# A change to a kernel

A Trainium2 kernel in raw Bass. Each change is traced through the code before it is run; then its result is given, and at the end why.

## The inputs

From the reference program:

~~~python
kernel_name = 'mk_lm_tower_d1_tok_ids512_r4_189e75'
~~~

The reference program's inputs, by name, type and shape:

~~~text
x: int32 [128, 128]
L0_tok_weight: float32 [12500, 128]
L0_tok_num_value: int32 [12500]
L0_tok_is_num: bool [12500]
L0_attn_Wq: float32 [128, 512]
L0_attn_Wkv: float32 [128, 1024]
L0_attn_scale: float32 [8]
L0_attn_mix_pre: float32 [8, 8]
L0_attn_mix_post: float32 [8, 8]
L0_attn_Wout: float32 [512, 128]
L0_attn_bout: float32 [128]
L0_ffn_Wr_sp: float32 [128, 8]
L0_ffn_br_sp: float32 [8]
L0_ffn_Wr_fq: float32 [128, 8]
L0_ffn_br_fq: float32 [8]
L0_ffn_Ws1: float32 [128, 512]
L0_ffn_bs1: float32 [512]
L0_ffn_Ws2: float32 [512, 128]
L0_ffn_bs2: float32 [128]
L0_ffn_W1_sp: float32 [8, 128, 512]
L0_ffn_b1_sp: float32 [8, 512]
L0_ffn_W2_sp: float32 [8, 512, 128]
L0_ffn_b2_sp: float32 [8, 128]
L0_ffn_W1_fq: float32 [8, 128, 512]
L0_ffn_b1_fq: float32 [8, 512]
L0_ffn_W2_fq: float32 [8, 512, 128]
L0_ffn_b2_fq: float32 [8, 128]
~~~

## The kernel

This version passes the check below. Parts that the changes do not touch are left out, as marked.

~~~python
from contextlib import ExitStack
import concourse.bass as bass
from concourse import mybir
F32 = mybir.dt.float32
F32R = mybir.dt.float32r
BF16 = mybir.dt.bfloat16
I32 = mybir.dt.int32
U8 = mybir.dt.uint8
ALU = mybir.AluOpType
ACT = mybir.ActivationFunctionType
X_AXIS = mybir.AxisListType.X
P = 128
VOCAB, D = 12500, 128
B, N = 128, 128
TILES = B * N // P
H, DH = 8, 64
HD = H * DH
HC = HD // P
E, FF = 8, 512
FC = FF // P
CAP = 1280
ROWS = E * CAP
BANKS = 2
RE = BANKS * E
# ... lines 25 to 31 left out
HEAD = 8
# ... lines 33 to 38 stand in the diff
BATCH = 8
LATE = TILES - 2 * BATCH
VR = VOCAB // P
REST = VOCAB - VR * P
VS = VR + 1
VC = 8
CHUNKS = -(-VS // VC)
def need(eng, sem, count, most=None):
    if isinstance(count, int):
        if most is not None:
            count = min(count, most)
        if count <= 0:
            return
    eng.wait_ge(sem, count)
def need_apart(eng, sem, count):
    need(eng, sem, count)
    if not isinstance(count, int):
        eng.nop(nofuse=True)
class Chain:
    def __init__(self, eng, sem):
        self.eng, self.sem, self.n, self.at = eng, sem, 0, None
    def inc(self, ins):
        self.n += 1
        ins.then_inc(self.sem, 1)
# ... lines 63 to 74 left out
        self.at = (i, first, per, self.n)
    def leave(self, rounds):
        _, _, per, before = self.at
        assert self.n - before == per, (self.n - before, per)
        self.n = before + per * rounds
        self.at = None
def pipelined(eng, step, body, first, last, lead, end, chain=None, per=0):
    for t in range(-lead, first * body):
        step(0, t)
    with eng.Fori(first, last) as i:
        if chain:
            chain.enter(i, first, per)
        for k in range(body):
            step(i, k)
        if chain:
            chain.leave(last - first)
    for t in range(last * body, end):
        step(0, t)
def build(nc, x, weight, num_value, is_num, Wq, Wkv, scale, mix_pre, mix_post, Wout, bout,
# ... lines 94 to 101 stand in the diff
        ident = keep("ident", [P, P])
        h_sb = keep("h_sb", [P, TILES * D])
# ... lines 104 to 117 stand in the diff
                    for n in ("M_hi", "M_lo", "N_hi", "N_lo")}
            masked = [s.enter_context(nc.sbuf_tensor(f"masked{k}", [P, H * N], F32)) for k in range(2)]
            off_diag = s.enter_context(nc.sbuf_tensor("off_diag", [P, N], I32))
# ... lines 121 to 133 stand in the diff
        self.wr, self.br_b, self.bout_b = sb("wr", [P, RE]), sb("br_b", [P, RE]), sb("bout_b", [P, D])
        self.tri = sb("tri", [P, P], BF16)
        self.ones = sb("ones", [P, P], BF16)
        self.rank, self.rank_i = sb("rank", [P, E]), sb("rank_i", [P, E], I32)
        self.chosen = sb("chosen", [P, (BATCH + 1) * RE], BF16)
# ... lines 139 to 144 stand in the diff
        self.w1_hi, self.w1_lo = sb(f"w1_hi{k}", [P, FF], F32R), sb(f"w1_lo{k}", [P, FF], F32R)
        self.b1_c, self.b2_b = sb(f"b1_{k}", [P, FC]), sb(f"b2_{k}", [P, D])
def load_expert(sp, weights, e, slot, sem):
    W1, b1, W2, b2 = weights
    if len(W1.shape) == 3:
        W1, b1, W2, b2 = (t[bass.ds(e, 1)] for t in weights)
        src = (W1.rearrange("o d f -> (o d) f"), b1.rearrange("o (c p) -> p (o c)", p=P),
               W2.rearrange("o (c p) d -> p (o c) d", p=P), b2.to_broadcast([P, D]))
    else:
        src = (W1, b1.rearrange("(c p) -> p c", p=P), W2.rearrange("(c p) d -> p c d", p=P),
               b2.rearrange("(o d) -> o d", o=1).to_broadcast([P, D]))
    for dst, one in zip((slot.w1[:, :], slot.b1_c[:, :], slot.w2[:, :, :], slot.b2_b[:, :]), src):
        sp.dma_start(dst, one, allow_slow_non_contiguous=True).then_inc(sem, 16)
def split_expert(nc, dve, slot, s_hi, s_lo, count):
    nc.vector.tensor_copy(slot.w1_hi[:, :], slot.w1[:, :]).then_inc(s_hi, 1)
    dve.wait_ge(s_hi, count)
    nc.vector.tensor_tensor(slot.w1_lo[:, :], slot.w1[:, :], slot.w1_hi[:, :].bitcast(F32), ALU.subtract).then_inc(s_lo, 1)
def setup(nc, x, weight, num_value, is_num, Wq, Wkv, scale, mix_pre, mix_post, Wout,
          bout, Wr_sp, br_sp, Wr_fq, br_fq, table, sent, ident, ids, mats, masked, off_diag, h_sb, zeros, C):
    CH = VC * D
    KR = 2 * VC
    def rows_of(c):
        return VC if c < CHUNKS - 1 else VS - VC * (CHUNKS - 1)
    def cols(c):
        return slice(c * CH, c * CH + rows_of(c) * D)
    with ExitStack() as s:
        def sb(name, shape, dt=F32):
            return s.enter_context(nc.sbuf_tensor(name, shape, dt))
        def pb(name, width):
            return s.enter_context(nc.psum_tensor(name, [P, width], F32))
        def sem(name):
            return s.enter_context(nc.semaphore(name))
# ... lines 177 to 180 left out
        part = sb("part", [P, 4, VS])
# ... lines 182 to 209 left out
        S = {n: sem("s_" + n) for n in names}
# ... lines 211 to 213 left out
        block = s.enter_context(nc.Block())
# ... lines 215 to 217 left out
        def _(pool):
# ... lines 219 to 256 left out
            for c in range(CHUNKS):
# ... lines 258 to 265 left out
                if c == 0:
# ... lines 267 to 270 left out
                    link.inc(nc.gpsimd.iota(C.rank_i[:, :], [[-1, E]], base=E, channel_multiplier=0))
                    made["rank_i"] = link.n
                if c == 1:
# ... lines 274 to 280 stand in the diff
            sp.dma_start(isn[:, 0:VR], is_num[0:P * VR].rearrange("(p r) -> p r", p=P)).then_inc(S["num"], 16)
# ... lines 282 to 284 left out
            sp.dma_start(h_sb[:, cols(0)], w_main[:, cols(0)]).then_inc(s_row[0], 16)
            for dst, src in ((wq[:, :], Wq), (wkv[:, :], Wkv),
# ... lines 287 to 289 left out
                sp.dma_start(dst, src, allow_slow_non_contiguous=True).then_inc(S["weights"], 16)
# ... lines 291 to 421 left out
        def _(dve):
# ... lines 423 to 476 left out
            dve.wait_ge(S["hi"], 1)
            link.inc(nc.vector.tensor_tensor(mats["M_lo"][:, :], ps_m[:, :], mats["M_hi"][:, :].bitcast(F32), ALU.subtract))
            for half, src in enumerate((ps_t, ps_c)):
                at = slice(half * 512, (half + 1) * 512)
                dve.wait_ge(S["hi"], 2 + half)
                link.inc(nc.vector.tensor_tensor(mats["N_lo"][:, at], src[:, :], mats["N_hi"][:, at].bitcast(F32), ALU.subtract))
            link.wait()
def send(nc, sent, x2, to_row, t, b, sem):
# ... lines 485 to 493 stand in the diff
    with ExitStack() as s:
        def sb(name, shape, dt=F32):
            return s.enter_context(nc.sbuf_tensor(name, shape, dt))
        def pb(name, cols):
            return s.enter_context(nc.psum_tensor(name, [P, cols], F32))
        def sem(name):
            return s.enter_context(nc.semaphore(name))
# ... lines 501 to 504 left out
        xT_hi = sb("xT_hi", [P, 4, 2 * N], F32R)
        xT_lo = sb("xT_lo", [P, 4, 2 * N], F32R)
        w_hi = [sb(f"w_hi{k}", [P, 2, H, N], F32R) for k in range(2)]
        w_lo = [sb(f"w_lo{k}", [P, 2, H, N], F32R) for k in range(2)]
# ... lines 509 to 527 left out
        slot = sb("slot", [P, BATCH * BANKS])
# ... lines 529 to 532 left out
        ps_x = pb("ps_x", 512)
        ps_o = pb("ps_o", 512)
# ... lines 535 to 542 left out
        S = {n: sem("a_" + n) for n in names}
        s_got = [sem(f"a_got{k}") for k in range(8)]
        s_sent = [sem(f"a_sent{k}") for k in range(8)]
        block = s.enter_context(nc.Block())
        def live(i, k):
            return not isinstance(i, int) or 0 <= BODY * i + k < TILES
        def tile(i, k):
            return i * BODY + k
        def group(i, k):
            return i * (BODY // 2) + k // 2
# ... lines 553 to 563 left out
        def _(sp):
            load_expert(sp, bank, 0, first, first.loaded)
            W1, b1, W2, _ = shared
            for dst, src in ((ws1[:, :], W1), (ws2[:, :, :], W2.rearrange("(c p) d -> p c d", p=P)),
                             (bs1_c[:, :], b1.rearrange("(c p) -> p c", p=P))):
                sp.dma_start(dst, src, allow_slow_non_contiguous=True).then_inc(S["head_w"], 16)
            for b in range(BANKS):
# ... lines 571 to 577 stand in the diff
            def step(i, k):
                j = k % 4
                if live(i, k - 2):
                    need(pool, S["rtot"], tile(i, k - 1))
                    need(pool, S["turned"], tile(i, k - 3))
                    nc.gpsimd.tensor_tensor(prob[k % 2][:, :].rearrange("p (g j) -> p g j", g=H),
                                            expd[k % 2][:, :].rearrange("p (g j) -> p g j", g=H),
                                            rtotal[k % 2][:, :].unsqueeze(2).to_broadcast([P, H, N]),
                                            ALU.mult).then_inc(S["normed"], 1)
# ... lines 587 to 628 left out
        def _(pe):
            def step(i, k):
# ... lines 631 to 697 left out
                if live(i, k - 3):
# ... lines 699 to 702 left out
                    for n, (lhs, rhs) in enumerate(((hi, "N_hi"), (hi, "N_lo"), (lo, "N_hi"))):
                        for half in range(2):
                            mm = nc.tensor.matmul(ps_ut[:, half * 512:(half + 1) * 512], lhs,
                                                  mats[rhs][:, half * 512:(half + 1) * 512], start=(n == 0), stop=(n == 2))
                    mm.then_inc(S["u_made"], 1)
                if j == 2 and live(i, k - 10):
# ... lines 709 to 715 stand in the diff
                        pe.wait_ge(S["head_made"], n + 1)
# ... lines 717 to 721 left out
                        mm.then_inc(S["head_turned"], 1)
# ... lines 723 to 768 left out
                    need(act, S["turned"], tile(i, k - 2))
# ... lines 770 to 775 left out
                        need(act, S["scored"], tile(i, 2 * m) - 2)
# ... lines 777 to 805 left out
        def _(dve):
# ... lines 807 to 811 left out
            def step(i, k):
# ... lines 813 to 830 left out
                    need(dve, S["scored"], tile(i, k + 1))
# ... lines 832 to 841 left out
                if live(i, 2 * (k // 2 + 1)):
                    m = k // 2 + 1
                    for q in (2 * (k % 2), 2 * (k % 2) + 1):
                        need(dve, S["w_hi"], group(i, 2 * m) * 4 + q + 1)
                        dst, hi = (w[m % 2][:, :, 2 * q:2 * q + 2, :].rearrange("p b g j -> p g b j") for w in (w_lo, w_hi))
                        nc.vector.tensor_tensor(dst, ps_w[q % 2][:, :].rearrange("p (g b j) -> p g b j", g=2, b=2),
                                                hi.bitcast(F32), ALU.subtract).then_inc(S["w_lo"], 1)
                next(route, None)
                if j in (1, 2) and live(i, k - 8 - (j == 1)):
# ... lines 851 to 854 left out
                    for b in range(2):
# ... lines 856 to 865 stand in the diff
                        link.inc(nc.vector.tensor_copy(n2[:, :, 1], rstd[a][:, 4:8]))
# ... lines 867 to 897 left out
                    nc.vector.tensor_tensor(xT_lo[:, c, :], ps_x[:, 0:2 * N], xT_hi[:, c, :].bitcast(F32), ALU.subtract).then_inc(S["xlo"], 1)
# ... lines 899 to 938 left out
            def router(i, k):
# ... lines 940 to 971 left out
                if at == 3:
# ... lines 973 to 983 left out
                    link.inc(nc.vector.tensor_copy(slots[:, bass.ds(c, BATCH * BANKS)], slot[:, :]))
# ... lines 985 to 1109 stand in the diff
                        nc.tensor.matmul(ps_h[c][:, f, :], hi, xT_hi[c][:, :], start=True, stop=False)
                        nc.tensor.matmul(ps_h[c][:, f, :], lo, xT_hi[c][:, :], start=False, stop=False)
                        mm = nc.tensor.matmul(ps_h[c][:, f, :], hi, xT_lo[c][:, :], start=False, stop=True)
                    mm.then_inc(S["up"], 1)
                if live(i, k - 1):
                    c, w = (k - 1) % 2, side(k - 1)
                    need(pe, S["gelu"], group(i, k))
                    need(pe, S["out"], group(i, k) - 2)
                    for b in range(2):
                        for f in range(FC):
# ... lines 1120 to 1125 stand in the diff
            def step(i, k):
                if live(i, k + 1):
                    c = (k + 1) % 2
                    need(act, S["turned"], group(i, k) + 2)
                    need(act, S["up"], group(i, k))
                    nc.scalar.activation(xT_hi[c][:, :], ps_x[c][:, 0:G], ACT.Copy).then_inc(S["xhi"], 1)
                if live(i, k):
                    c = k % 2
# ... lines 1134 to 1155 stand in the diff
                if live(i, k + 1):
# ... lines 1157 to 1240 stand in the diff
        "L0_ffn_b1_sp", "L0_ffn_W2_sp", "L0_ffn_b2_sp", "L0_ffn_W1_fq", "L0_ffn_b1_fq", "L0_ffn_W2_fq", "L0_ffn_b2_fq"]
# ... lines 1242 to 1255 left out
~~~

## The check

Each version is built for the chip and then run in the instruction-level simulator with its race detector on. The run must end, and the outputs must be finite and agree with the reference within bounds. A version can fail by a data race, a semaphore race, a deadlock, NaN or inf, wrong values, a read of memory that it has not written, or a refusal by the build. The simulator fills memory that was never written with NaN and refuses most reads of bytes that still belong to an earlier tile. The race detector takes semaphore waits and drains, with what follows from them, as order. Queue order serves between TensorE's matmuls and transposes, except in the row-tile case below; on another engine it does not order a compute instruction's write after an earlier compute instruction's read, whatever the distance. It also counts as data races, when nothing orders them, two engines on one PSUM bank and 32-partition quadrant, reads included; two matmuls from different row tiles of one tiling mode into one bank and quadrant; and two Pool instructions in which different Q7 cores both read or both write the same 16 partitions, the cores being counted from each operand's start partition. A wait on an engine's compute instruction covers its earlier compute instructions. Most reads of SBUF or PSUM bytes last written under another tensor's name are refused, padding included.

## Change 1, to the kernel above

~~~diff
--- before.py
+++ after.py
@@ -33,6 +33,9 @@
 ZERO_ROWS = 10
 FILLS = ROWS // P // ZERO_ROWS
 DROPPED = 1 << 20
+WIDE = D + 4
+CLEAR_ROWS = 8
+CLEARS = B * N // P // CLEAR_ROWS
 GROUP = 2 * P
 EACH = CAP // GROUP
 RING = EACH
@@ -94,8 +97,8 @@
           Wr_sp, br_sp, Wr_fq, br_fq, Ws1, bs1, Ws2, bs2,
           W1_sp, b1_sp, W2_sp, b2_sp, W1_fq, b1_fq, W2_fq, b2_fq, out):
     table = nc.dram_tensor("table", (VOCAB, D), F32).ap()
-    sent = [nc.dram_tensor(f"sent_{b}", (ROWS, D), F32).ap() for b in ("sp", "fq")]
-    answered = [nc.dram_tensor(f"answered_{b}", (ROWS, D), F32).ap() for b in ("sp", "fq")]
+    sent = [nc.dram_tensor(f"sent_{b}", (ROWS, WIDE), F32).ap() for b in ("sp", "fq")]
+    answers = [nc.dram_tensor(f"answers_{b}", (B * N, D), F32).ap() for b in ("sp", "fq")]
     with ExitStack() as whole:
         def keep(name, shape, dt=F32):
             return whole.enter_context(nc.sbuf_tensor(name, shape, dt))
@@ -104,14 +107,16 @@
         ids = keep("ids", [P, B], I32)
         slots = keep("slots", [P, TILES * BANKS], I32)
         gates = keep("gates", [P, TILES * BANKS])
-        x2 = [keep(f"x2_{k}", [P, D]) for k in range(16)]
+        x2 = keep("x2", [P, 16, WIDE])
         to_row = [keep(f"to_row{k}", [P, BATCH * BANKS], I32) for k in range(2)]
         norm2 = keep("norm2", [P, TILES * 2])
+        s_scattered = [whole.enter_context(nc.semaphore(f"scattered{k}")) for k in range(RING)]
+        s_cleared = whole.enter_context(nc.semaphore("s_cleared"))
         banks = ((W1_sp, b1_sp, W2_sp, b2_sp), (W1_fq, b1_fq, W2_fq, b2_fq), (Ws1, bs1, Ws2, bs2))
         first = ExpertSlot(keep, 0)
         first.loaded, first.s_hi, first.s_lo = (whole.enter_context(nc.semaphore(n)) for n in ("w_loaded", "w_hi", "w_lo"))
         with ExitStack() as s:
-            zeros = s.enter_context(nc.sbuf_tensor("zeros", [P, ZERO_ROWS * D], F32))
+            zeros = s.enter_context(nc.sbuf_tensor("zeros", [P, ZERO_ROWS, WIDE], F32))
             s_zeroed = s.enter_context(nc.semaphore("s_zeroed"))
             C = RouterConstants(lambda n, shape, dt=F32: s.enter_context(nc.sbuf_tensor(n, shape, dt)))
             mats = {n: s.enter_context(nc.sbuf_tensor(n, [P, H * D], F32R))
@@ -121,13 +126,11 @@
             setup(nc, x, weight, num_value, is_num, Wq, Wkv, scale, mix_pre, mix_post, Wout,
                   bout, Wr_sp, br_sp, Wr_fq, br_fq, table, sent, ident, ids, mats, masked, off_diag, h_sb, zeros, C)
             attention(nc, banks[0], banks[2], first, C, table, sent, ident, h_sb, ids, slots,
-                      gates, norm2, x2, to_row, mats, masked, off_diag, zeros, s_zeroed)
-        acc = keep("acc", [P, TILES * D])
-        rows = [keep(f"rows{k}", [P, 2, D]) for k in range(RING)]
-        s_in = [whole.enter_context(nc.semaphore(f"in{k}")) for k in range(RING)]
-        for which in range(3):
-            feed_forward(nc, which, banks, first, bs2, sent, x2, to_row, answered, ident, h_sb, slots, gates, norm2, acc,
-                         rows, s_in, out.rearrange("b n d -> (b n) d"))
+                      gates, norm2, x2, to_row, mats, masked, off_diag, zeros, s_zeroed, answers, s_cleared)
+        res = [keep(f"res{k}", [P, 2, D]) for k in range(RING)]
+        tokens = [keep(f"tokens{k}", [P, 2], I32) for k in range(RING)]
+        experts(nc, banks, first, sent, x2, to_row, answers, ident, res, tokens, s_scattered, s_cleared)
+        shared_ffn(nc, first, answers, ident, h_sb, gates, norm2, res, s_scattered, out.rearrange("b n d -> (b n) d"))
 class RouterConstants:
     def __init__(self, sb):
         self.power, self.var = sb("power", [P, 8]), sb("var", [P, 8])
@@ -139,6 +142,7 @@
         self.carry = sb("carry", [P, RE])
         self.mv1 = [sb(f"mv1_{k}", [P, 4, 2]) for k in range(2)]
         self.mv2 = [sb(f"mv2_{k}", [P, 4, 2]) for k in range(2)]
+        self.token_i, self.token = sb("token_i", [P, TILES], I32), sb("token", [P, TILES])
 class ExpertSlot:
     def __init__(self, sb, k):
         self.w1, self.w2 = sb(f"w1_{k}", [P, FF]), sb(f"w2_{k}", [P, FC, D])
@@ -274,7 +278,10 @@
                     link.wait()
                     link.inc(nc.gpsimd.affine_select(out=C.tri[:, :], in_=C.tri[:, :], compare_op=ALU.is_ge, fill=0.0,
                                                      base=0, pattern=[[1, P]], channel_multiplier=-1))
-            link(nc.gpsimd.memset(zeros[:, :], 0.0))
+            link.inc(nc.gpsimd.iota(C.token_i[:, :], [[P, TILES]], base=0, channel_multiplier=1))
+            link(nc.gpsimd.memset(zeros[:, :, :], 0.0))
+            link.inc(nc.gpsimd.tensor_copy(C.token[:, :], C.token_i[:, :]))
+            link(nc.gpsimd.memset(zeros[:, :, D], float(DROPPED)))
         @block.sync
         def _(sp):
             sp.dma_start(num_i[:, 0:VR], num_value[0:P * VR].rearrange("(p r) -> p r", p=P)).then_inc(S["num"], 16)
@@ -485,9 +492,9 @@
     c = (t % BATCH) * BANKS + b
     nc.gpsimd.indirect_dma_start(
         sent[b], bass.IndirectOffsetOnAxis(ap=to_row[(t // BATCH) % 2][:, c:c + 1], axis=0),
-        x2[t % 16][:, :], None, bounds_check=ROWS - 1, oob_is_err=False).then_inc(sem, 16)
+        x2[:, t % 16, :], None, bounds_check=ROWS - 1, oob_is_err=False).then_inc(sem, 16)
 def attention(nc, bank, shared, first, C, table, sent, ident, h_sb, ids, slots, gates, norm2,
-              x2, to_row, mats, masked, off_diag, zeros, s_zeroed):
+              x2, to_row, mats, masked, off_diag, zeros, s_zeroed, answers, s_cleared):
     BODY, FIRST, LAST, LEAD, END = 16, 2, 7, 12, TILES + 20
     GROUPS, QUADS = TILES // 2, TILES // 4
     LOGIT_COL, CUM_COL = D, D + BATCH * RE
@@ -571,7 +578,12 @@
                 z_t = sent[b].rearrange("(p n r) d -> n p (r d)", p=P, r=ZERO_ROWS)
                 for n in range(FILLS):
                     sp.wait_ge(S["scored"], b * FILLS + n + 1)
-                    sp.dma_start(z_t[n], zeros[:, :]).then_inc(s_zeroed, 16)
+                    sp.dma_start(z_t[n], zeros[:, :, :].rearrange("p r d -> p (r d)")).then_inc(s_zeroed, 16)
+            for b in range(BANKS):
+                a_t = answers[b].rearrange("(p n r) d -> n p r d", p=P, r=CLEAR_ROWS)
+                for n in range(CLEARS):
+                    sp.wait_ge(S["scored"], BANKS * FILLS + 2 * (b * CLEARS + n + 1))
+                    sp.dma_start(a_t[n], zeros[:, 0:CLEAR_ROWS, 0:D]).then_inc(s_cleared, 16)
         @block.gpsimd
         def _(pool):
             link = Chain(pool, S["pchain"])
@@ -709,7 +721,7 @@
                     need(pe, S["x2"], group(i, k - 10) + 2)
                     need(pe, S["xlo"], group(i, k + 2) + 1, GROUPS)
                     for b in range(4):
-                        mm = nc.tensor.transpose(ps_x[:, b * N:(b + 1) * N], x2[(k - 10 + b) % 16][:, :], ident[:, :])
+                        mm = nc.tensor.transpose(ps_x[:, b * N:(b + 1) * N], x2[:, (k - 10 + b) % 16, 0:D], ident[:, :])
                     mm.then_inc(S["x2_turned"], 1)
                 for n in head_stages(i, k):
                     if n < HEAD:
@@ -856,10 +868,12 @@
                         t = t0 + b
                         a = ((t // 4) % 2, t % 4)
                         mean, rs = mv2[a[0]][:, a[1], 0:1], rstd[a[0]][:, 4 + a[1]:5 + a[1]]
-                        ins = nc.vector.tensor_scalar(x2[t % 16][:, :], h_sb[:, bass.ds(tile(i, t) * D, D)], mean, rs,
+                        ins = nc.vector.tensor_scalar(x2[:, t % 16, 0:D], h_sb[:, bass.ds(tile(i, t) * D, D)], mean, rs,
                                                       ALU.subtract, ALU.mult)
                     ins.then_inc(S["x2"], 1)
                     if j == 2:
+                        q0 = (k - 10) % 16
+                        link.inc(nc.vector.tensor_copy(x2[:, q0:q0 + 4, D], C.token[:, bass.ds(tile(i, k - 10), 4)]))
                         n2 = norm2[:, bass.ds(tile(i, k - 10) * 2, 8)].rearrange("p (t c) -> p t c", c=2)
                         a = ((k - 10) // 4) % 2
                         link.inc(nc.vector.tensor_copy(n2[:, :, 0], mv2[a][:, :, 0]))
@@ -985,125 +999,92 @@
                     nc.vector.tensor_tensor(to_row[((k - 19) // BATCH) % 2][:, :], slot[:, :], over[:, :], ALU.add).then_inc(S["routed"], 1)
             pipelined(dve, step, BODY, FIRST, LAST, LEAD, END, link, VCHAIN)
             link.wait()
-def feed_forward(nc, which, banks, first, bs2, sent, x2, to_row, answered, ident, h_sb, slots, gates, norm2, acc,
-                 rows, s_in, out):
-    routed = which < 2
-    name = ("sp", "fq", "sh")[which]
+def experts(nc, banks, first, sent, x2, to_row, answers, ident, res, tokens, s_scattered, s_cleared):
     G = GROUP
-    GROUPS = EACH * E if routed else B * N // G - HEAD
-    BODY, FIRST, LAST = (2 * EACH, 1, GROUPS // (2 * EACH) - 1) if routed else (4, 1, GROUPS // 4 - 1)
-    PER = BODY * TILES // GROUPS if routed else 2 * BODY
+    GROUPS = EACH * E
+    ALL = BANKS * GROUPS
+    BODY = 2 * EACH
+    PAIRS = ALL // BODY
+    LOOPS = ((1, E // 2 - 1), (E // 2 + 1, PAIRS - 1))
     LOADS = 64
-    BEFORE = which * E
-    INDICES = 4 if which == 2 else 2
+    LATES = TILES - LATE
+    LATE_AT = (*range(BODY), *range(3 * BODY, 3 * BODY + LATES - BODY))
     with ExitStack() as s:
         def sb(n, shape, dt=F32):
-            return s.enter_context(nc.sbuf_tensor(f"{name}_{n}", shape, dt))
+            return s.enter_context(nc.sbuf_tensor(f"ex_{n}", shape, dt))
         def sem(n):
-            return s.enter_context(nc.semaphore(f"{name}_{n}"))
-        slot = [first, ExpertSlot(sb, 1) if routed else None]
+            return s.enter_context(nc.semaphore(f"ex_{n}"))
+        slot = [first, ExpertSlot(sb, 1)]
+        rows = [sb(f"rows{k}", [P, 2, WIDE]) for k in range(RING)]
         xT_hi = [sb(f"xT_hi{k}", [P, G], F32R) for k in range(2)]
         xT_lo = [sb(f"xT_lo{k}", [P, G], F32R) for k in range(2)]
         hid = [sb(f"hid{k}", [P, FC, G]) for k in range(2)]
-        res = [sb(f"res{k}", [P, 2, D]) for k in range(2)]
-        back = [sb(f"back{k}", [P, D]) for k in range(8)] if which else []
-        back_i = [sb(f"back_i{k}", [P, 8], I32) for k in range(INDICES)]
-        part = [sb(f"part{k}", [P, 2, D]) for k in range(2)]
-        ps_x = [s.enter_context(nc.psum_tensor(f"{name}_ps_x{k}", [P, 512], F32)) for k in range(2)]
-        ps_h = [s.enter_context(nc.psum_tensor(f"{name}_ps_h{k}", [P, FC, G], F32)) for k in range(2)]
-        ps_o = [s.enter_context(nc.psum_tensor(f"{name}_ps_o{k}", [P, 512], F32)) for k in range(2)]
-        S = {n: sem(n) for n in ("turned", "xhi", "xlo", "up", "gelu", "down", "out")}
-        S.update({n: sem(n) for n in (("index", "added", "late"), ("index", "added"), ("index", "rows", "part"))[which]})
+        ps_x = [s.enter_context(nc.psum_tensor(f"ex_ps_x{k}", [P, 512], F32)) for k in range(2)]
+        ps_h = [s.enter_context(nc.psum_tensor(f"ex_ps_h{k}", [P, FC, G], F32)) for k in range(2)]
+        ps_o = [s.enter_context(nc.psum_tensor(f"ex_ps_o{k}", [P, 512], F32)) for k in range(2)]
+        S = {n: sem(n) for n in ("turned", "xhi", "xlo", "up", "gelu", "down", "out", "late")}
         S["w_hi"], S["w_lo"] = first.s_hi, first.s_lo
-        s_w = [first.loaded, sem("loaded") if routed else None]
-        s_put = [sem(f"put{k}") for k in range(2)]
-        s_back = [sem(f"back{k}") for k in range(8)] if which else []
-        if which == 2:
-            one_i, one_back, one_out = sb("one_i", [P, 1], I32), sb("one_back", [P, D]), sb("one_out", [P, D])
-            for n in ("one_index", "one_back", "one_out", "one_put"):
-                S[n] = sem(n)
+        s_w = [first.loaded, sem("loaded")]
+        s_in = [sem(f"in{k}") for k in range(RING)]
         block = s.enter_context(nc.Block())
         def live(i, k):
-            return not isinstance(i, int) or 0 <= BODY * i + k < GROUPS
+            return not isinstance(i, int) or 0 <= BODY * i + k < ALL
         def group(i, k):
             return i * BODY + k
         def expert(i, k):
-            return i * 2 + k // EACH if routed else 0
-        def opens(k):
-            return k % EACH == 0
-        def side(w):
-            return (w // EACH) % 2 if routed else 0
+            return i * 2 + k // EACH
+        def side(k):
+            return (k // EACH) % 2
         def opening(i, a):
-            return routed and opens(a) and (not isinstance(i, int) or 0 < BODY * i + a <= GROUPS)
+            return a % EACH == 0 and (not isinstance(i, int) or 0 < BODY * i + a <= ALL)
         def loads(i, a):
-            return (i + a // (2 * EACH) + 1 + (which * E // 2 if side(a) == 0 else 0)) * LOADS
-        def gathered(k):
-            return range(k * PER // BODY, (k + 1) * PER // BODY)
-        def tile(i, t):
-            return i * PER + t + (0 if routed else 2 * HEAD)
-        def round_of(i, t, ring):
-            return i * (PER // ring) + t // ring
-        def head_tile(i, k):
-            if which < 2:
-                return None
-            if isinstance(i, int) and k in (-3, -1, 1):
-                return (2 * HEAD - 2, 2 * HEAD - 1, 0)[(k + 3) // 2], (k + 3) // 2
-            if k % 4 != 1 or not live(i, k):
-                return None
-            return i + k // 4, i + k // 4 + 2
-        def dram_rows(t, i, k):
-            return t[bass.ds((group(i, k) + (0 if routed else HEAD)) * G, G), :].rearrange("(s p) d -> p s d", p=P)
+            return (i + a // BODY + 1) * LOADS
+        def ring(i, k):
+            return i * (BODY // RING) + k // RING
+        def bank_of(i, k, bank):
+            return bank if not isinstance(i, int) else (BODY * i + k) // GROUPS
+        def looped(eng, step):
+            def unrolled(lo, hi):
+                for t in range(lo, hi):
+                    step(0, t, None)
+            unrolled(-4, LOOPS[0][0] * BODY)
+            for bank, (lo, hi) in enumerate(LOOPS):
+                with eng.Fori(lo, hi) as i:
+                    for k in range(BODY):
+                        step(i, k, bank)
+                unrolled(hi * BODY, LOOPS[1][0] * BODY if bank == 0 else ALL + 2)
         @block.sync
         def _(sp):
-            if which == 0:
-                sp.dma_start(part[0][:, 0, :], bs2.rearrange("(o d) -> o d", o=1).to_broadcast([P, D])).then_inc(S["index"], 16)
-            def step(i, k):
+            def step(i, k, bank):
                 a = k + 4
                 if opening(i, a):
-                    need(sp, S["w_lo"], expert(i, a) - 1 + BEFORE)
+                    need(sp, S["w_lo"], expert(i, a) - 1)
                     need_apart(sp, S["down"], group(i, a) - EACH)
                     need_apart(sp, S["out"], group(i, a) - EACH)
+                    b = bank_of(i, a, bank)
+                    load_expert(sp, banks[b], expert(i, a) - b * E, slot[side(a)], s_w[side(a)])
+                if live(i, a):
+                    b = bank_of(i, a, bank)
+                    need(sp, S["xlo"], group(i, a) - RING + 1)
                     if isinstance(i, int) and group(i, a) == GROUPS:
-                        load_expert(sp, banks[which + 1], 0, slot[0], s_w[0])
-                    else:
-                        load_expert(sp, banks[which], expert(i, a), slot[side(a)], s_w[side(a)])
-                if routed and live(i, a) and not (which == 1 and isinstance(i, int) and group(i, a) < 4):
-                    need(sp, S["turned"], group(i, a) - RING + 1)
-                    sp.dma_start(rows[a % RING][:, :, :], dram_rows(sent[which], i, a)).then_inc(s_in[a % RING], 16)
-                if which == 0 and isinstance(i, int) and 0 <= group(i, a) - GROUPS < 4:
-                    sp.wait_ge(S["turned"], group(i, a) - RING + 1)
-                    sp.wait_ge(S["late"], 16 * (TILES - LATE))
-                    sp.dma_start(rows[a % RING][:, :, :], dram_rows(sent[1], i, a - GROUPS)).then_inc(s_in[a % RING], 16)
-                if live(i, k - 1):
-                    need(sp, S["out"], group(i, k))
-                    dst = dram_rows(answered[which], i, k - 1) if routed else dram_rows(out, i, k - 1)
-                    sp.dma_start(dst, res[(k - 1) % 2][:, :, :]).then_inc(s_put[(k - 1) % 2], 16)
-                if head_tile(i, k - 3):
-                    t, n = head_tile(i, k - 3)
-                    need(sp, S["one_out"], n + 1)
-                    sp.dma_start(out[bass.ds(t * P, P), :], one_out[:, :]).then_inc(S["one_put"], 16)
-            pipelined(sp, step, BODY, FIRST, LAST, 4, GROUPS + 2)
-            for k in range(2):
-                sp.wait_ge(s_put[k], 16 * GROUPS // 2)
-            if which == 2:
-                sp.wait_ge(S["one_put"], 16 * 2 * HEAD)
+                        sp.wait_ge(S["late"], 16 * LATES)
+                    src = sent[b][bass.ds((group(i, a) - b * GROUPS) * G, G), :]
+                    sp.dma_start(rows[a % RING][:, :, :], src.rearrange("(s p) d -> p s d", p=P)).then_inc(s_in[a % RING], 16)
+            looped(sp, step)
         @block.tensor
         def _(pe):
-            def step(i, k):
+            def step(i, k, bank):
                 if live(i, k + 1):
-                    c = (k + 1) % 2
-                    if routed:
-                        pe.wait_ge(s_in[(k + 1) % RING], (i * (BODY // RING) + (k + 1) // RING + 1 + which * GROUPS // RING) * 16)
-                    else:
-                        need(pe, S["rows"], group(i, k + 1) + 1)
+                    c, r = (k + 1) % 2, (k + 1) % RING
+                    pe.wait_ge(s_in[r], (ring(i, k + 1) + 1) * 16)
                     need(pe, S["xlo"], group(i, k))
                     for b in range(2):
-                        mm = nc.tensor.transpose(ps_x[c][:, b * P:(b + 1) * P], rows[(k + 1) % (RING if routed else 2)][:, b, :], ident[:, :])
+                        mm = nc.tensor.transpose(ps_x[c][:, b * P:(b + 1) * P], rows[r][:, b, 0:D], ident[:, :])
                     mm.then_inc(S["turned"], 1)
                 if live(i, k):
                     c, w = k % 2, side(k)
                     need(pe, S["xlo"], group(i, k) + 1)
-                    need(pe, S["w_lo"], expert(i, k) + 1 + BEFORE)
+                    need(pe, S["w_lo"], expert(i, k) + 1)
                     need(pe, S["gelu"], group(i, k) - 1)
                     for f in range(FC):
                         hi, lo = slot[w].w1_hi[:, f * P:(f + 1) * P], slot[w].w1_lo[:, f * P:(f + 1) * P]
@@ -1120,6 +1101,155 @@
                             mm = nc.tensor.matmul(ps_o[c][:, b * D:(b + 1) * D], hid[c][:, f, b * P:(b + 1) * P],
                                                   slot[w].w2[:, f, :], start=(f == 0), stop=(f == FC - 1))
                     mm.then_inc(S["down"], 1)
+            looped(pe, step)
+        @block.scalar
+        def _(act):
+            def step(i, k, bank):
+                if live(i, k + 1):
+                    c = (k + 1) % 2
+                    need(act, S["turned"], group(i, k) + 2)
+                    need(act, S["up"], group(i, k))
+                    nc.scalar.activation(xT_hi[c][:, :], ps_x[c][:, 0:G], ACT.Copy).then_inc(S["xhi"], 1)
+                if live(i, k):
+                    c = k % 2
+                    need(act, S["up"], group(i, k) + 1)
+                    need(act, S["down"], group(i, k) - 1)
+                    for f in range(FC):
+                        ins = nc.scalar.activation(hid[c][:, f, :], ps_h[c][:, f, :], ACT.Gelu, bias=slot[side(k)].b1_c[:, f:f + 1])
+                    ins.then_inc(S["gelu"], 1)
+            looped(act, step)
+        @block.vector
+        def _(dve):
+            def step(i, k, bank):
+                a = k + 2
+                if opening(i, a):
+                    dve.wait_ge(s_w[side(a)], loads(i, a))
+                    need(dve, S["up"], group(i, a) - EACH)
+                    split_expert(nc, dve, slot[side(a)], S["w_hi"], S["w_lo"], expert(i, a) + 1)
+                if live(i, k + 1):
+                    c, r = (k + 1) % 2, (k + 1) % RING
+                    need(dve, S["xhi"], group(i, k) + 2)
+                    need(dve, s_scattered[r], ring(i, k + 1) * 32)
+                    nc.vector.tensor_copy(tokens[r][:, :], rows[r][:, :, D])
+                    nc.vector.tensor_tensor(xT_lo[c][:, :], ps_x[c][:, 0:G], xT_hi[c][:, :].bitcast(F32), ALU.subtract).then_inc(S["xlo"], 1)
+                if live(i, k - 1):
+                    c, r = (k - 1) % 2, (k - 1) % RING
+                    need(dve, S["down"], group(i, k))
+                    plus = slot[side(k - 1)].b2_b[:, :].unsqueeze(1).to_broadcast([P, 2, D])
+                    nc.vector.tensor_tensor(res[r][:, :, :], ps_o[c][:, 0:G].rearrange("p (b d) -> p b d", b=2), plus,
+                                            ALU.add).then_inc(S["out"], 1)
+            looped(dve, step)
+        @block.gpsimd
+        def _(pool):
+            pool.wait_ge(s_cleared, 16 * BANKS * CLEARS)
+            def step(i, k, bank):
+                if isinstance(i, int) and k in LATE_AT:
+                    send(nc, sent, x2, to_row, LATE + LATE_AT.index(k), 1, S["late"])
+                if live(i, k - 1):
+                    r, b = (k - 1) % RING, bank_of(i, k - 1, bank)
+                    need_apart(pool, S["out"], group(i, k))
+                    for half in range(2):
+                        nc.gpsimd.indirect_dma_start(
+                            answers[b], bass.IndirectOffsetOnAxis(ap=tokens[r][:, half:half + 1], axis=0),
+                            res[r][:, half, :], None, bounds_check=B * N - 1, oob_is_err=False).then_inc(s_scattered[r], 16)
+            looped(pool, step)
+def shared_ffn(nc, first, answers, ident, h_sb, gates, norm2, res, s_scattered, out):
+    G = GROUP
+    GROUPS = B * N // G - HEAD
+    BODY, FIRST, LAST = 4, 1, GROUPS // 4 - 1
+    BACK = 4
+    LOADS, ALL = 64 * (E + 1), BANKS * EACH * E
+    with ExitStack() as s:
+        def sb(n, shape, dt=F32):
+            return s.enter_context(nc.sbuf_tensor(f"sh_{n}", shape, dt))
+        def sem(n):
+            return s.enter_context(nc.semaphore(f"sh_{n}"))
+        x = [sb(f"x{k}", [P, 2, D]) for k in range(2)]
+        xT_hi = [sb(f"xT_hi{k}", [P, G], F32R) for k in range(2)]
+        xT_lo = [sb(f"xT_lo{k}", [P, G], F32R) for k in range(2)]
+        hid = [sb(f"hid{k}", [P, FC, G]) for k in range(2)]
+        back = [[sb(f"back{b}_{k}", [P, 2, D]) for k in range(BACK)] for b in range(BANKS)]
+        part = [sb(f"part{k}", [P, 2, D]) for k in range(2)]
+        one_back = [sb(f"one_back{b}", [P, D]) for b in range(BANKS)]
+        one_part, one_out = sb("one_part", [P, D]), sb("one_out", [P, D])
+        ps_x = [s.enter_context(nc.psum_tensor(f"sh_ps_x{k}", [P, 512], F32)) for k in range(2)]
+        ps_h = [s.enter_context(nc.psum_tensor(f"sh_ps_h{k}", [P, FC, G], F32)) for k in range(2)]
+        ps_o = [s.enter_context(nc.psum_tensor(f"sh_ps_o{k}", [P, 512], F32)) for k in range(2)]
+        S = {n: sem(n) for n in ("rows", "turned", "xhi", "xlo", "up", "gelu", "down", "based", "half", "part", "out",
+                                 "one_back", "one_based", "one_part", "one_out", "one_put")}
+        s_put = [sem(f"put{k}") for k in range(2)]
+        s_back = [sem(f"back{k}") for k in range(BACK)]
+        block = s.enter_context(nc.Block())
+        def live(i, k):
+            return not isinstance(i, int) or 0 <= BODY * i + k < GROUPS
+        def group(i, k):
+            return i * BODY + k
+        def tile(i, k, b):
+            return (group(i, k) + HEAD) * 2 + b
+        def dram_rows(t, i, k):
+            return t[bass.ds((group(i, k) + HEAD) * G, G), :].rearrange("(s p) d -> p s d", p=P)
+        def head_tile(i, k):
+            if isinstance(i, int) and k in (-3, -1, 1):
+                return (2 * HEAD - 2, 2 * HEAD - 1, 0)[(k + 3) // 2], (k + 3) // 2
+            if k % 4 != 1 or not live(i, k):
+                return None
+            return i + k // 4, i + k // 4 + 2
+        @block.sync
+        def _(sp):
+            for k in range(RING):
+                sp.wait_ge(s_scattered[k], 32 * ALL // RING)
+            def step(i, k):
+                if head_tile(i, k):
+                    t, n = head_tile(i, k)
+                    need(sp, S["one_out"], n)
+                    for b in range(BANKS):
+                        sp.dma_start(one_back[b][:, :], answers[b][bass.ds(t * P, P), :]).then_inc(S["one_back"], 16)
+                a = k + 2
+                if live(i, a):
+                    need(sp, S["part"], group(i, a) - BACK + 1)
+                    for b in range(BANKS):
+                        sp.dma_start(back[b][a % BACK][:, :, :], dram_rows(answers[b], i, a)).then_inc(s_back[a % BACK], 16)
+                if live(i, k - 1):
+                    need(sp, S["out"], group(i, k))
+                    sp.dma_start(dram_rows(out, i, k - 1), res[(k - 1) % 2][:, :, :]).then_inc(s_put[(k - 1) % 2], 16)
+                if head_tile(i, k - 3):
+                    t, n = head_tile(i, k - 3)
+                    need(sp, S["one_out"], n + 1)
+                    sp.dma_start(out[bass.ds(t * P, P), :], one_out[:, :]).then_inc(S["one_put"], 16)
+            pipelined(sp, step, BODY, FIRST, LAST, 4, GROUPS + 2)
+            for k in range(2):
+                sp.wait_ge(s_put[k], 16 * GROUPS // 2)
+            sp.wait_ge(S["one_put"], 16 * 2 * HEAD)
+        @block.tensor
+        def _(pe):
+            def step(i, k):
+                if live(i, k + 1):
+                    c = (k + 1) % 2
+                    need(pe, S["rows"], group(i, k + 1) + 1)
+                    need(pe, S["xlo"], group(i, k))
+                    for b in range(2):
+                        mm = nc.tensor.transpose(ps_x[c][:, b * P:(b + 1) * P], x[c][:, b, :], ident[:, :])
+                    mm.then_inc(S["turned"], 1)
+                if live(i, k):
+                    c = k % 2
+                    need(pe, S["xlo"], group(i, k) + 1)
+                    pe.wait_ge(first.s_lo, BANKS * E + 1)
+                    need(pe, S["gelu"], group(i, k) - 1)
+                    for f in range(FC):
+                        hi, lo = first.w1_hi[:, f * P:(f + 1) * P], first.w1_lo[:, f * P:(f + 1) * P]
+                        nc.tensor.matmul(ps_h[c][:, f, :], hi, xT_hi[c][:, :], start=True, stop=False)
+                        nc.tensor.matmul(ps_h[c][:, f, :], lo, xT_hi[c][:, :], start=False, stop=False)
+                        mm = nc.tensor.matmul(ps_h[c][:, f, :], hi, xT_lo[c][:, :], start=False, stop=True)
+                    mm.then_inc(S["up"], 1)
+                if live(i, k - 1):
+                    c = (k - 1) % 2
+                    need(pe, S["gelu"], group(i, k))
+                    need(pe, S["out"], group(i, k) - 2)
+                    for b in range(2):
+                        for f in range(FC):
+                            mm = nc.tensor.matmul(ps_o[c][:, b * D:(b + 1) * D], hid[c][:, f, b * P:(b + 1) * P],
+                                                  first.w2[:, f, :], start=(f == 0), stop=(f == FC - 1))
+                    mm.then_inc(S["down"], 1)
             pipelined(pe, step, BODY, FIRST, LAST, 4, GROUPS + 2)
         @block.scalar
         def _(act):
@@ -1134,22 +1264,17 @@
                     need(act, S["up"], group(i, k) + 1)
                     need(act, S["down"], group(i, k) - 1)
                     for f in range(FC):
-                        ins = nc.scalar.activation(hid[c][:, f, :], ps_h[c][:, f, :], ACT.Gelu, bias=slot[side(k)].b1_c[:, f:f + 1])
+                        ins = nc.scalar.activation(hid[c][:, f, :], ps_h[c][:, f, :], ACT.Gelu, bias=first.b1_c[:, f:f + 1])
                     ins.then_inc(S["gelu"], 1)
             pipelined(act, step, BODY, FIRST, LAST, 4, GROUPS + 2)
         @block.vector
         def _(dve):
             def step(i, k):
-                a = k + 2
-                if opening(i, a):
-                    dve.wait_ge(s_w[side(a)], loads(i, a))
-                    need(dve, S["up"], group(i, a) - EACH)
-                    split_expert(nc, dve, slot[side(a)], S["w_hi"], S["w_lo"], expert(i, a) + 1 + BEFORE)
-                if not routed and live(i, k + 2):
+                if live(i, k + 2):
                     need(dve, S["turned"], group(i, k) + 1)
                     for b in range(2):
-                        t = tile(i, 2 * (k + 2) + b)
-                        ins = nc.vector.tensor_scalar(rows[k % 2][:, b, :], h_sb[:, bass.ds(t * D, D)],
+                        t = tile(i, k + 2, b)
+                        ins = nc.vector.tensor_scalar(x[k % 2][:, b, :], h_sb[:, bass.ds(t * D, D)],
                                                       norm2[:, bass.ds(t * 2, 1)], norm2[:, bass.ds(t * 2 + 1, 1)],
                                                       ALU.subtract, ALU.mult)
                     ins.then_inc(S["rows"], 1)
@@ -1157,84 +1282,54 @@
                     c = (k + 1) % 2
                     need(dve, S["xhi"], group(i, k) + 2)
                     nc.vector.tensor_tensor(xT_lo[c][:, :], ps_x[c][:, 0:G], xT_hi[c][:, :].bitcast(F32), ALU.subtract).then_inc(S["xlo"], 1)
-                if which == 1 and live(i, k - 1):
-                    for t in gathered(k - 1):
-                        n = tile(i, t)
-                        dve.wait_ge(s_back[t % 8], (round_of(i, t, 8) + 1) * 16)
-                        a = acc[:, bass.ds(n * D, D)]
-                        nc.vector.scalar_tensor_tensor(a, back[t % 8][:, :], gates[:, bass.ds(n * 2, 1)], a,
-                                                       ALU.mult, ALU.add).then_inc(S["added"], 1)
                 if live(i, k - 1):
-                    c = (k - 1) % 2
-                    if which == 2:
-                        need(dve, S["out"], group(i, k) - 2)
-                        for b in range(2):
-                            t = 2 * (k - 1) + b
-                            n = tile(i, t)
-                            dve.wait_ge(s_back[t % 8], (round_of(i, t, 8) + 1) * 16)
-                            ins = nc.vector.scalar_tensor_tensor(part[c][:, b, :], back[t % 8][:, :], gates[:, bass.ds(n * 2 + 1, 1)],
-                                                                 acc[:, bass.ds(n * D, D)], ALU.mult, ALU.add)
-                        ins.then_inc(S["part"], 1)
+                    c, r = (k - 1) % 2, (k - 1) % BACK
+                    need(dve, S["out"], group(i, k) - 2)
+                    dve.wait_ge(s_back[r], (i * (BODY // BACK) + (k - 1) // BACK + 1) * 32)
+                    need(dve, S["based"], group(i, k))
+                    for b in range(2):
+                        t = tile(i, k - 1, b)
+                        ins = nc.vector.scalar_tensor_tensor(part[c][:, b, :], back[0][r][:, b, :], gates[:, bass.ds(t * 2, 1)],
+                                                             h_sb[:, bass.ds(t * D, D)], ALU.mult, ALU.add)
+                    ins.then_inc(S["half"], 1)
+                    need(dve, S["half"], group(i, k))
+                    for b in range(2):
+                        t = tile(i, k - 1, b)
+                        ins = nc.vector.scalar_tensor_tensor(part[c][:, b, :], back[1][r][:, b, :], gates[:, bass.ds(t * 2 + 1, 1)],
+                                                             part[c][:, b, :], ALU.mult, ALU.add)
+                    ins.then_inc(S["part"], 1)
                     need(dve, S["down"], group(i, k))
                     need(dve, s_put[c], (i * (BODY // 2) + (k - 1) // 2) * 16)
-                    if which == 2:
-                        need(dve, S["part"], group(i, k))
-                        plus = part[c][:, :, :]
-                    else:
-                        plus = slot[side(k - 1)].b2_b[:, :].unsqueeze(1).to_broadcast([P, 2, D])
-                    nc.vector.tensor_tensor(res[c][:, :, :], ps_o[c][:, 0:G].rearrange("p (b d) -> p b d", b=2), plus,
+                    need(dve, S["part"], group(i, k))
+                    nc.vector.tensor_tensor(res[c][:, :, :], ps_o[c][:, 0:G].rearrange("p (b d) -> p b d", b=2), part[c][:, :, :],
                                             ALU.add).then_inc(S["out"], 1)
                 if head_tile(i, k - 2):
                     t, n = head_tile(i, k - 2)
-                    dve.wait_ge(S["one_back"], (n + 1) * 16)
+                    dve.wait_ge(S["one_back"], (n + 1) * 32)
+                    dve.wait_ge(S["one_based"], n + 1)
                     need(dve, S["one_put"], n * 16)
-                    nc.vector.scalar_tensor_tensor(one_out[:, :], one_back[:, :], gates[:, bass.ds(t * 2 + 1, 1)],
-                                                   acc[:, bass.ds(t * D, D)], ALU.mult, ALU.add).then_inc(S["one_out"], 1)
-                if head_tile(i, k):
-                    t, n = head_tile(i, k)
-                    need(dve, S["one_out"], n)
-                    nc.vector.tensor_copy(one_i[:, :], slots[:, bass.ds(t * 2 + 1, 1)]).then_inc(S["one_index"], 1)
-                a = k + (3 if which == 2 else 1)
-                if which and live(i, a):
-                    ts = gathered(a)
-                    nc.vector.tensor_copy(back_i[a % INDICES][:, 0:2 * len(ts)],
-                                          slots[:, bass.ds(tile(i, ts[0]) * 2, 2 * len(ts))]).then_inc(S["index"], 1)
+                    nc.vector.scalar_tensor_tensor(one_part[:, :], one_back[0][:, :], gates[:, bass.ds(t * 2, 1)],
+                                                   h_sb[:, bass.ds(t * D, D)], ALU.mult, ALU.add).then_inc(S["one_part"], 1)
+                    dve.wait_ge(S["one_part"], n + 1)
+                    nc.vector.scalar_tensor_tensor(one_out[:, :], one_back[1][:, :], gates[:, bass.ds(t * 2 + 1, 1)],
+                                                   one_part[:, :], ALU.mult, ALU.add).then_inc(S["one_out"], 1)
             pipelined(dve, step, BODY, FIRST, LAST, 4, GROUPS + 2)
         @block.gpsimd
         def _(pool):
-            if which == 0:
-                pool.wait_ge(S["index"], 16)
-                per = TILES // 16
-                with pool.Fori(0, 16) as i:
-                    at = bass.ds(i * (per * D), per * D)
-                    nc.gpsimd.tensor_tensor(acc[:, at].rearrange("p (t d) -> p t d", t=per),
-                                            h_sb[:, at].rearrange("p (t d) -> p t d", t=per),
-                                            part[0][:, 0, :].unsqueeze(1).to_broadcast([P, per, D]), ALU.add).then_inc(S["added"], 1)
-                for t in range(LATE, TILES):
-                    send(nc, sent, x2, to_row, t, 1, S["late"])
-                pool.wait_ge(S["added"], 16)
-                pool.wait_ge(S["late"], 16 * (TILES - LATE))
-                return
-            bank = which - 1
+            pool.wait_ge(first.loaded, LOADS)
             def step(i, k):
                 if head_tile(i, k):
-                    _, n = head_tile(i, k)
-                    need_apart(pool, S["one_index"], n + 1)
-                    nc.gpsimd.indirect_dma_start(one_back[:, :], None, answered[bank],
-                                                 bass.IndirectOffsetOnAxis(ap=one_i[:, 0:1], axis=0)).then_inc(S["one_back"], 16)
-                a = k + (2 if which == 2 else 0)
-                if not live(i, a):
-                    return
-                ts = gathered(a)
-                c = a % INDICES
-                need_apart(pool, S["index"], group(i, a) + 1)
-                for n, t in enumerate(ts):
-                    nc.gpsimd.indirect_dma_start(back[t % 8][:, :], None, answered[bank],
-                                                 bass.IndirectOffsetOnAxis(ap=back_i[c][:, 2 * n + bank:2 * n + bank + 1], axis=0)
-                                                 ).then_inc(s_back[t % 8], 16)
+                    t, _ = head_tile(i, k)
+                    nc.gpsimd.tensor_tensor(h_sb[:, bass.ds(t * D, D)], h_sb[:, bass.ds(t * D, D)], first.b2_b[:, :],
+                                            ALU.add).then_inc(S["one_based"], 1)
+                if live(i, k):
+                    need_apart(pool, S["rows"], group(i, k) + 1)
+                    at = bass.ds(tile(i, k, 0) * D, 2 * D)
+                    nc.gpsimd.tensor_tensor(h_sb[:, at].rearrange("p (t d) -> p t d", t=2), h_sb[:, at].rearrange("p (t d) -> p t d", t=2),
+                                            first.b2_b[:, :].unsqueeze(1).to_broadcast([P, 2, D]), ALU.add).then_inc(S["based"], 1)
             pipelined(pool, step, BODY, FIRST, LAST, 4, GROUPS + 2)
 PCHAIN = 12
-VCHAIN = 92
+VCHAIN = 96
 _INS = ["x", "L0_tok_weight", "L0_tok_num_value", "L0_tok_is_num", "L0_attn_Wq", "L0_attn_Wkv", "L0_attn_scale",
         "L0_attn_mix_pre", "L0_attn_mix_post", "L0_attn_Wout", "L0_attn_bout", "L0_ffn_Wr_sp", "L0_ffn_br_sp",
         "L0_ffn_Wr_fq", "L0_ffn_br_fq", "L0_ffn_Ws1", "L0_ffn_bs1", "L0_ffn_Ws2", "L0_ffn_bs2", "L0_ffn_W1_sp",
~~~

### Trace

1. Hunks in order.
- Constants: WIDE = 132, CLEAR_ROWS = 8, CLEARS = 16384/128/8 = 16.
- DRAM: `sent` rows grow to 132 floats; `answers` is indexed by token.
- SBUF: `x2` becomes one [P, 16, 132] tensor and `zeros` [P, 10, 132]. `res`, `tokens`, `s_scattered` and `s_cleared` are new and outlive the blocks. `rows` moves into `experts`.
- RouterConstants gains `token_i` and `token`.
- Pool setup gains an iota, a cast and a DROPPED column.
- `send` moves `x2[:, t % 16, :]`. SP adds clears of `answers`. The PE transpose reads `0:D`. DVE writes `0:D` and adds a copy into column D.
- `feed_forward` is split into `experts` (80 groups, scatter by token) and `shared_ffn` (direct reads of `answers`). VCHAIN goes from 92 to 96.

2. Setup on Pool. `link(nc.gpsimd.memset(zeros[:, :, :], 0.0))` writes all 10*132 floats per partition, and the later memset sets index 128 of each row to 1048576. The two overlap. Chain's call form is left out, so its wait is not visible here; its use beside `link.inc` implies one. Every byte of `zeros` has a writer, indices 129 to 131 included.

3. Fills and clears. A fill moves 10 rows of 132, so a partition of `z_t[n]` holds 1320 elements on both sides. A clear moves `[P, 8, 128]` on both sides. The scored thresholds run from 18 to 16+64 = 80, below 128 tiles. No stall arises there.

4. Who writes `x2`? The old tile was [P, 128], written whole by `x2[t % 16][:, :]`. Now there are two writers: `x2[:, t % 16, 0:D]` gives indices 0 to 127, and `x2[:, q0:q0 + 4, D]` gives index 128. The slot has 132 floats. Indices 129, 130 and 131 have no writer in any changed line. `x2` has a new shape, so an unchanged line indexing the old list could not fill this padding slot by slot; no printed line does.

5. Who reads it? `send` passes `x2[:, t % 16, :], None, bounds_check=ROWS - 1`, that is 132 floats per partition. For tile 0 it reads slot 0 indices 0 to 131, and 12 bytes per partition were never written. Tile 16 reuses slot 0 with the same three indices untouched; tile 127 reads slot 15 alike. `x2` is allocated with `keep` before the inner stack, so these bytes have no earlier owner either: they hold the NaN fill. The read occurs on every schedule, first in attention.

6. Does the NaN get consumed? It lands in `sent`, then in `rows`. The transpose reads `rows[r][:, b, 0:D]` and the token copy reads `rows[r][:, :, D]`, so no arithmetic takes it. The output values would stay right; the fault is the read itself, which the check names as a failure.

7. Order of the token column. The copy comes after the x2 increment, so does send see it? `to_row` is written later on DVE with S["routed"], and a wait on that covers the earlier copy. The waits for ring reuse before the x2 write are among left-out lines. The copy runs at j = 2 once per four tiles, four times per body of 16: 92 + 4 = 96 matches VCHAIN.

8. `experts` counts: EACH = 5, BODY = 10, ALL = 80, PAIRS = 8, LOOPS = ((1,3),(5,7)). Unrolled steps are -4..9, 30..49 and 70..81. LATE_AT = 0..9 and 30..35, sixteen sends for tiles 112..127. SP waits late ≥ 256 at k = 36, before group 40. Pool's send at k = 35 needs out ≥ 34 only, and groups through 39 are already loaded, so no cycle forms.

9. Rings. For group 5, SP waits xlo ≥ 1, which follows group 0's transpose and token copy. DVE before tokens[0] for group 5 waits scattered[0] ≥ 32. Pool scatters group 0 at step 1 after out ≥ 1. A middle case, group 45, waits 9*32 = 288, the sum of groups 0, 5, ..., 40. The last, group 79, waits 15*32. The ring of `res` is covered by that same wait.

10. Weight counts. At a = 80 `bank_of` gives 2 and expert 16 - 16 = 0, the shared weights into slot 0. Slot 0 loads are 8 + 1 = 9, times 64 equals LOADS, and s_lo reaches 17 = BANKS*E + 1. Both match.

11. Lifetime of `zeros`. The clears increment only `s_cleared`, and its sole wait is Pool's in `experts`. `zeros` was freed at the end of the inner stack, and `res` is allocated next. If the allocator puts res[0] there, DVE's first out write has no wait on `s_cleared`: its chain is s_in, turned, xhi, up, gelu, down. The Trainium skill's DMA section says completion is not FIFO per issuing engine, so the s_in wait does not cover the clears. Whether the block's exit waits for DMAs is not printed. This is a possible data race, met after the sends.

12. `shared_ffn`. SP waits scattered[k] ≥ 32*80/5 = 512 on each of five before reading `answers`. DVE reaches `res` only after s_back, so it is ordered after the scatters. `half` and `part` are waited on before reuse on DVE. Pool's h_sb addition waits on `rows`, so DVE's read of h_sb is past, and `based` guards the later read. These close.

13. Weighing. The unwritten padding of `x2` is read by the first send on every schedule, before anything in `experts`. The freed `zeros` under unfinished clears comes second and depends on placement. The forecast is a refusal for a read of never-written memory; the remaining doubt is whether the simulator tests a DMA's source bytes.

Verdict before the run: it reads memory that it has not written, or goes out of bounds (chance of passing: 27 in 100).

### Result

The version read memory that it had not written, or went out of bounds.

~~~text
RuntimeError: Attempt to read data for sbuf tensor x2 (id: 11) accessed memory that's partially uninitialized
~~~

## Trying a fix

Step 5 found this fault: the "partially uninitialized" tensor x2 in the message is what `send` reads at full width 132, while steps 4 and 5 leave indices 129 to 131 of each slot unwritten. The token copy must cover the padding, since every send already waits for it.

~~~diff
--- before.py
+++ after.py
@@ -874,5 +874,5 @@
                     if j == 2:
                         q0 = (k - 10) % 16
-                        link.inc(nc.vector.tensor_copy(x2[:, q0:q0 + 4, D], C.token[:, bass.ds(tile(i, k - 10), 4)]))
+                        link.inc(nc.vector.tensor_copy(x2[:, q0:q0 + 4, D:WIDE], C.token[:, bass.ds(tile(i, k - 10), 4)].unsqueeze(2).to_broadcast([P, 4, WIDE - D])))
                         n2 = norm2[:, bass.ds(tile(i, k - 10) * 2, 8)].rearrange("p (t c) -> p t c", c=2)
                         a = ((k - 10) // 4) % 2
~~~

One copy now writes indices 128 to 131 of four slots, so each send reads 132 written floats. Chain counts, VCHAIN and space stay the same. The broadcast form already stands for `rtotal`. The doubt left is a hidden fault: step 11's reuse of `zeros`, though later row loads on the same rings likely put their writes after the reads of the clears. Chance of passing: 80 in 100.

The patched version passed the check.

The pass confirms that `x2` is now fully written where `send` reads it; the patched version was not run on a chip. The patch cures the fault, keeps all that the change set out to do, and puts the token in the three padding columns. "every send already waits for it" rests on left-out lines of attention. "must" is too strong: a separate copy into those columns beside the token copy would serve.

## Why change 1 failed

The deciding rule is the check's: most reads of memory that the version has not written fail, a DMA's source such as this one included, whatever later readers do with the bytes. Before the change, the row that a send moved was as wide as the row that `nc.vector.tensor_scalar` wrote, so no padding existed.

On a chip the padding would be copied into `sent` and `rows` and then ignored: the transpose takes `rows[r][:, b, 0:D]`, and the token copy takes `rows[r][:, :, D]`. By the code only the checker objects; a chip run is not run.

The trace in hindsight. The trace's forecast was right; steps 4 and 5 decided it and hold. The result settles that the simulator tests a DMA's source bytes, the doubt left in step 13.

Step 11 is too strong on `zeros`. The clears only read it, and within one ring a later packet's write comes after an earlier packet's read. The clears and the row loads are both issued by SP over 128 partitions, so by the Trainium skill's DMA section both use 16 engines. A full `s_in` count therefore puts those reads in the past, and DVE's first write to `res` follows from it. The lines stand unchanged in the patched version, which passed.

Step 2 rested on Chain's left-out call form, and step 7 partly on left-out ring waits.

To carry over. When a change widens a buffer's row for padding or an extra field, add up the columns its writers cover and compare them with the columns that each DMA or instruction reads, even if later readers ignore the padding.
